# Graph attention layers, an iterated feed-forward and a routed expert layer

A Trainium2 kernel in Tile, and a series of changes to it. Each change is traced through the code, then its result is given.

Each `attention` call walks units of one destination chunk, one head and a few source blocks. For a unit, `step_of` (Activation, sometimes DVE) writes sign bytes into an `st` tile, DVE turns them with the edge mask into two masks, above and below, and `products` multiplies both with `vals` on the TensorEngine into the PSUM tiles `acc0` and `acc1`. `LEAD` and `LAG` set how many units the steps run ahead of the masking and the matmuls run behind it. Two generators are advanced between units: `close` finishes the previous head and stores its rows, and `make` converts, transposes and stores the sixteen mask pieces of the next chunk in `edges`, which `load_mask` reads back. `tc.manual_schedule` keeps Activation and DVE in code order, while the framework's tracked dependences and slot releases order everything else.

## The inputs

The reference program's inputs, by name, type and shape:

~~~text
x: float32 [4096, 256]
adj: int32 [4096, 4096]
L0_gnn_W: float32 [4, 256, 64]
L0_gnn_a1: float32 [4, 64]
L0_gnn_a2: float32 [4, 64]
L0_ffn_ln_w: float32 [256]
L0_ffn_ln_b: float32 [256]
L0_ffn_W: float32 [256, 256]
L0_ffn_b: float32 [256]
L1_gnn_t: float32 []
L1_gnn_W1: float32 [4, 256, 64]
L1_gnn_a1: float32 [4, 128]
L1_gnn_W2: float32 [4, 256, 64]
L1_gnn_a2: float32 [4, 128]
L1_ffn_router_w1: float32 [256, 128]
L1_ffn_router_b1: float32 [128]
L1_ffn_router_w2: float32 [128, 6]
L1_ffn_router_b2: float32 [6]
L1_ffn_expert_w1: float32 [6, 256, 256]
L1_ffn_expert_b1: float32 [6, 256]
L1_ffn_expert_w2: float32 [6, 256, 256]
L1_ffn_expert_b2: float32 [6, 256]
L1_ffn_expert_w3: float32 [6, 256, 256]
L1_ffn_expert_b3: float32 [6, 256]
~~~

## The kernel

This version passes the check below. Parts that the changes do not touch are left out, as marked.

~~~python
import functools
import math
from contextlib import ExitStack
import concourse.bass as bass
import concourse.tile as tile
from concourse import mybir
from concourse.masks import make_identity
from concourse._compat import with_exitstack
F32 = mybir.dt.float32
BF16 = mybir.dt.bfloat16
F16 = mybir.dt.float16
I32 = mybir.dt.int32
I8 = mybir.dt.int8
F8 = mybir.dt.float8e4
AF = mybir.ActivationFunctionType
OP = mybir.AluOpType
AX = mybir.AxisListType
PSUM = bass.MemoryType.PSUM
DRAM = bass.MemoryType.DRAM
P = 128
C = 256
KC = C // P
H = 4
D = C // H
E = 6
G = 4
EPS = 1e-5
LEAK = 0.2
ONE8 = float(0x38)
FFN_STEPS = 30
DV = D + 1
SCALE = 2.0**-4
LOW = 2.0**11
TINY = 1e-30
def bcast_rows(ap, n=P):
    return bass.AP(tensor=ap.tensor, offset=ap.offset, ap=[[0, n]] + [list(x) for x in ap.ap])
@with_exitstack
def gnn_ffn_kernel(ctx: ExitStack, tc: tile.TileContext, a: dict, out: bass.AP):
    nc = tc.nc
    x, adj = a["x"], a["adj"]
    N = x.shape[0]
    NT = N // P
    NG = NT // G
    GR = G * P
    NJ = NT // 2
    TR = 2 * P
    NJC = NT // 8
    const = ctx.enter_context(tc.tile_pool(name="const", bufs=1))
    keep = ctx.enter_context(tc.tile_pool(name="keep", bufs=1))
    stream = ctx.enter_context(tc.tile_pool(name="stream", bufs=4))
    dram = ctx.enter_context(tc.tile_pool(name="dram", bufs=1, space=DRAM))
    ident = const.tile([P, P], F32, name="ident")
    make_identity(nc, ident)
    mone = const.tile([P, 1], F32, name="mone")
    nc.gpsimd.memset(mone, -1.0)
    ones = const.tile([2 * H, P], F32, name="ones")
    nc.gpsimd.memset(ones, 1.0)
    lnscale = const.tile([P, 1], F32, name="lnscale")
    nc.gpsimd.memset(lnscale, math.log(SCALE * LOW))
    mhalf = const.tile([P, G], F32, name="mhalf")
    nc.gpsimd.memset(mhalf, -0.5)
    edges = dram.tile([NJC, G, P, 4, 8, TR], F8, name="edges")
    fd = dram.tile([2 * H, N], F32, name="fd")
    x1d = dram.tile([N, C], F32, name="x1d")
    x2d = dram.tile([N, C], F32, name="x2d")
    h1d = dram.tile([N, C], F32, name="h1d")
    x3d = dram.tile([N, C], F32, name="x3d")
    def rows_of(t, g):
        return t[g * GR : (g + 1) * GR, :].rearrange("(r p) c -> p r c", p=P)
    ahead = {}
    def rows_in():
        return stream.tile([P, G * C], F32, name="rows")
    def load_ahead(src, g, view=rows_of):
        t = rows_in().rearrange("p (r c) -> p r c", c=C)
        nc.sync.dma_start(t, view(src, g))
        ahead[g] = t
    def over_std(pool, src):
        st = pool.tile([P, G, 6], F32, name="ln_st")
        mv = pool.tile([P, G, 2], F32, name="ln_mv")
        for r in range(G):
            nc.vector.bn_stats(st[:, r, :], src[:, r, :])
        for r in range(G):
            nc.vector.bn_aggr(mv[:, r, :], st[:, r, :])
        rstd = pool.tile([P, G], F32, name="ln_rstd")
        nc.vector.tensor_scalar(rstd, mv[:, :, 1], EPS, None, op0=OP.add)
        nc.gpsimd.tensor_tensor(rstd, rstd, mhalf, OP.pow)
        return rstd, mv
    def transposed(psum, src, name="tp"):
        ps = psum.tile([P, KC, GR], F32, name=name)
        for k in range(KC):
            for r in range(G):
                nc.tensor.transpose(ps[:, k, r * P : (r + 1) * P], src[:, r, k * P : (k + 1) * P], ident)
        return ps
    mean = const.tile([P, P], F32, name="mean")
    nc.gpsimd.memset(mean, 1.0 / C)
    def weights(tag, W, a_src, a_dst, norm):
        w = keep.tile([P, KC, C + 2 * H], F32, name=f"{tag}_w")
        def load(pool):
            for k in range(KC):
                nc.scalar.dma_start(
                    w[:, k, :C].rearrange("p (h o) -> p h o", h=H),
                    W[:, k * P : (k + 1) * P, :].rearrange("h p o -> p h o"),
                )
            ab = pool.tile([P, 2, H, D], F32, name=f"{tag}_ab")
            nc.scalar.dma_start(ab[:, 0], bcast_rows(a_src))
            nc.scalar.dma_start(ab[:, 1], bcast_rows(a_dst))
            return ab
        def make(pool, small_ps, ab):
            prod = pool.tile([P, 2, H, D], F32, name="prod")
            for k in range(KC):
                wk = w[:, k, :C].rearrange("p (h o) -> p h o", h=H)
                for s in range(2):
                    nc.vector.tensor_tensor(prod[:, s], wk, ab[:, s], OP.mult)
                nc.vector.tensor_reduce(
                    w[:, k, C:].rearrange("p (s h) -> p s h", s=2), prod, axis=AX.X, op=OP.add
                )
            if norm:
                pt = small_ps()[:, : C + 2 * H]
                for k in range(KC):
                    nc.tensor.matmul(pt, mean, w[:, k, :], start=(k == 0), stop=(k == KC - 1))
                for k in range(KC):
                    nc.vector.tensor_tensor(w[:, k, :], w[:, k, :], pt, OP.subtract)
        return w, (load, make)
    def attention(tag, src, norm, w, others, chunks, first, ends, following):
        starts = [sum(chunks[:c]) for c in range(len(chunks))]
        CM = max(chunks)
        with ExitStack() as scope:
            lay = scope.enter_context(tc.tile_pool(name=f"{tag}_lay", bufs=1))
            vals = lay.tile([P, NT, H, 2, 2, DV], F16, name="vals")
            r = lay.tile([P, NT, H], F32, name="r")
            nf2 = lay.tile([P, NT, H], F32, name="nf2")
            hs = lay.tile([P, 1, H, DV], F32, name="hs")
            mask = scope.enter_context(tc.tile_pool(name=f"{tag}_mask", bufs=4))
            fpool = scope.enter_context(tc.tile_pool(name=f"{tag}_f", bufs=2))
            end = None if first else scope.enter_context(tc.tile_pool(name=f"{tag}_end", bufs=1))
            masks, f1b = {}, {}
            pieces = scope.enter_context(tc.tile_pool(name=f"{tag}_pieces", bufs=2)) if first else None
            def load_f1(c, h):
                n0, w = starts[c] * P, chunks[c] * P
                f1b[c, h] = fpool.tile([P, CM * P], F32, name="f1b")
                nc.sync.dma_start(f1b[c, h][:, :w], bcast_rows(fd[h, n0 : n0 + w]))
            def load_mask(c, g):
                m = masks[c, g] = mask.tile([P, 4, 8, TR], F8, name="m")
                nc.sync.dma_start(m, edges[c, g])
            arow, prow = {}, {}
            def load_piece(c, n):
                g, part = n // 4, n % 4
                i0 = c * CM * P + part * TR
                arow[n] = pieces.tile([P, 2, 8 * P], I32, name="rows_a", bufs=3)
                nc.sync.dma_start(
                    arow[n],
                    adj[i0 : i0 + TR, g * 8 * P : (g + 1) * 8 * P].rearrange("(p s) n -> p s n", s=2),
                )
            def to_bytes(n):
                prow[n] = pieces.tile([P, 8 * P, 2], I8, name="rows_p", bufs=2)
                nc.vector.tensor_scalar(
                    prow[n].rearrange("p n s -> p s n"), arow.pop(n), 0, ONE8, op0=OP.is_gt, op1=OP.mult
                )
            def turn(dst, n):
                nc.sync.dma_start_transpose(
                    dst.rearrange("p j n -> p (j n)").bitcast(BF16).rearrange("p (j n) -> p j n", j=8),
                    prow.pop(n).rearrange("p n s -> p (n s)").bitcast(BF16),
                )
            def first_masks(n):
                g, part = n // 4, n % 4
                if part == 0:
                    masks[0, g] = mask.tile([P, 4, 8, TR], F8, name="m")
                to_bytes(n)
                turn(masks[0, g][:, part], n)
                if part == 3:
                    nc.sync.dma_start(edges[0, g], masks[0, g])
            with ExitStack() as ps:
                prep = ps.enter_context(tc.tile_pool(name=f"{tag}_prep", bufs=1))
                work = ps.enter_context(tc.tile_pool(name=f"{tag}_pw", bufs=2))
                ps_h = ps.enter_context(tc.tile_pool(name=f"{tag}_pph", bufs=1, space=PSUM))
                ps_s = ps.enter_context(tc.tile_pool(name=f"{tag}_pps", bufs=1, space=PSUM))
                ps_m = ps.enter_context(tc.tile_pool(name=f"{tag}_ppm", bufs=1, space=PSUM))
                sums = ps_m.tile([P, C], F32, name="sums") if norm else None
                ps_t = ps.enter_context(tc.tile_pool(name=f"{tag}_ppt", bufs=1, space=PSUM))
                xs = None if norm else prep.tile([P, KC, NG], F32, name="xs")
                fs = prep.tile([P, NT, 2 * H], F32, name="fs")
                mb = prep.tile([P, 1, H], F32, name="mb")
                rows, xTs, halves, stds = {}, {}, {}, {}
                def small_ps():
                    return ps_s.tile([P, 512], F32, name="sp")
                def load(g):
                    if g in ahead:
                        rows[g] = ahead.pop(g)
                    else:
                        load_ahead(src, g)
                        rows[g] = ahead.pop(g)
                def columns(g):
# ... lines 193 to 196 left out
                    xT = xTs[g] = work.tile([P, KC, GR], F32, name="xT")
# ... lines 198 to 204 left out
                def greatest():
                    fm = prep.tile([P, 2 * H], F32, name="fm")
                    nc.vector.tensor_reduce(fm, fs[:, :G, :].rearrange("p t s -> p s t"), axis=AX.X, op=OP.max)
                    pt = small_ps()
                    nc.tensor.transpose(pt[: 2 * H, :P], fm, ident)
                    fx = prep.tile([2 * H, 1], F32, name="fx")
                    nc.vector.tensor_reduce(fx, pt[: 2 * H, :P], axis=AX.X, op=OP.max)
                    dm = prep.tile([2 * H, 2 * H], F32, name="dm")
                    nc.vector.tensor_scalar(dm, ident[: 2 * H, : 2 * H], fx, None, op0=OP.mult)
                    pt = small_ps()
                    nc.tensor.matmul(pt[:, : 2 * H], ones, dm, start=True, stop=True)
                    nc.vector.tensor_copy(mb[:, 0, :], pt[:, H : 2 * H])
                def products(g):
                    xT = xTs.pop(g)
                    phs = []
                    for i in range(G):
                        if i % 2 == 0:
                            phs.append(ps_h.tile([P, 2, 512], F32, name=f"ph{i // 2}"))
# ... lines 223 to 231 left out
                    hc = work.tile([P, G, C], F32, name="hc", bufs=1)
                    for i, ph in enumerate(phs):
                        t = g * G + 2 * i
                        f = ph[:, :, C : C + 2 * H]
                        if norm:
# ... lines 237 to 239 left out
                            )
                        else:
                            nc.vector.tensor_copy(fs[:, t : t + 2, :], f)
                        nc.scalar.copy(hc[:, 2 * i : 2 * i + 2, :], ph[:, :, :C])
                    if g == 0:
                        greatest()
                    gm = work.tile([P, G, H], F32, name="gm")
                    nc.vector.tensor_tensor(gm, fs[:, at, H:], mb.to_broadcast([P, G, H]), OP.subtract)
                    bd = work.tile([P, 2, G, H], F32, name="bd")
                    for part in range(2):
                        nc.scalar.activation(bd[:, part], gm, AF.Exp, bias=lnscale, scale=LEAK if part else 1.0)
                    pt = small_ps()
                    nc.tensor.transpose(
                        pt[: G * 2 * H, :P], fs[:, at, :].rearrange("p t s -> p (t s)"), ident
                    )
                    rows.pop(g)
                    if sums is not None:
                        for i in range(G):
                            nc.tensor.matmul(
                                sums,
                                stds[g][:, i : i + 1].to_broadcast([P, P]),
                                hc[:, i, :],
                                start=(g == 0 and i == 0),
                                stop=(g == NG - 1 and i == G - 1),
                            )
                    rt = work.tile([G * 2 * H, P], F32, name="rt")
# ... lines 266 to 268 left out
                    )
                    if (g + 1) * G == -(-chunks[0] // G) * G:
                        load_f1(0, 0)
                    b = bd
                    if norm:
                        b = work.tile([P, 2, G, H], F32, name="b")
                        nc.gpsimd.tensor_tensor(
                            b, bd, stds.pop(g)[:, None, :, None].to_broadcast([P, 2, G, H]), OP.mult
                        )
                    nc.gpsimd.tensor_scalar(nf2[:, at, :], fs[:, at, H:], -1.0, None, op0=OP.mult)
                    return hc, bd, b
                def upper(g, hc, bd, b):
                    at = slice(g * G, (g + 1) * G)
                    vs = []
                    for part in range(2):
                        v = halves[g, part] = work.tile([P, G, H, DV], F32, name="v", bufs=4)
                        nc.gpsimd.tensor_copy(v[:, :, :, D : D + 1], bd[:, part, :, :, None])
                        vs.append(v)
                    for part in range(2):
                        nc.vector.tensor_tensor(
                            vs[part][:, :, :, :D],
                            hc.rearrange("p i (h o) -> p i h o", h=H),
                            b[:, part, :, :, None].to_broadcast([P, G, H, D]),
                            OP.mult,
                        )
                    for part in range(2):
                        nc.scalar.activation(vals[:, at, :, part, 0, :], vs[part], AF.Copy, scale=1.0 / LOW)
                def lower(g):
                    at = slice(g * G, (g + 1) * G)
                    for part in range(2):
                        nc.vector.scalar_tensor_tensor(
                            vals[:, at, :, part, 1, :].rearrange("p t h c -> p (t h) c"),
                            vals[:, at, :, part, 0, :].rearrange("p t h c -> p (t h) c"),
                            -LOW,
                            halves.pop((g, part)).rearrange("p t h c -> p (t h) c"),
                            op0=OP.mult,
                            op1=OP.add,
                        )
                if first:
                    load_piece(0, 0)
                load(0)
                load(1)
                if first:
                    for n in (1, 2):
                        load_piece(0, n)
                if not first:
                    load_mask(0, 0)
                late = [functools.partial(make, prep, small_ps, get(prep)) for get, make in others]
                for g in range(NG + 2):
# ... lines 318 to 325 left out
                    if g < 2:
                        columns(g)
                    if g == 0 and late:
                        late.pop(0)()
                    if 1 <= g <= NG:
                        upper(g - 1, *now)
                    if first:
                        for n in range(2 * g, min(2 * g + 2, 16)):
                            first_masks(n)
                            if n + 3 < 16:
                                load_piece(0, n + 3)
                    elif g in (2, 4, 6):
                        load_mask(0, g // 2)
                    if g in (3, 5) and late:
                        late.pop(0)()
                nc.vector.tensor_tensor(r, fs[:, :, :H], mb.to_broadcast([P, NT, H]), OP.add)
                nc.scalar.activation(r, r, AF.Exp, scale=1.0 - LEAK)
                pt = sums
                if sums is None:
                    xt = prep.tile([P, KC], F32, name="xt")
                    nc.vector.tensor_reduce(xt, xs, axis=AX.X, op=OP.add)
                    xsb = prep.tile([P, KC, P], F32, name="xsb")
# ... lines 348 to 355 left out
            if first:
                end = scope.enter_context(tc.tile_pool(name=f"{tag}_end", bufs=1))
            work = scope.enter_context(tc.tile_pool(name=f"{tag}_work", bufs=2))
            ps_o = scope.enter_context(tc.tile_pool(name=f"{tag}_pso", bufs=1, space=PSUM))
            units = [(c, h, q) for c in range(len(chunks)) for h in range(H) for q in range(NJ)]
            steps, accs = {}, {}
            def step_of(at, s):
                if at >= len(units):
                    return
                c, h, q = units[at]
                if s == 0:
                    steps[at] = work.tile([P, 4, 2, TR], I8, name="st", bufs=4)
                out, f1, f2 = steps[at][:, :, s], f1b[c, h].rearrange("p (b n) -> p b n", n=TR), nf2[:, 2 * q + s, h : h + 1]
                if s == 1 and at % (6 if first and c + 1 < len(chunks) else 3) == 2:
                    nc.vector.tensor_scalar(out, f1, f2, -1.0, op0=OP.is_gt, op1=OP.mult)
                else:
                    nc.scalar.activation(out, f1, AF.Sign, bias=f2, scale=-1.0)
            def split(acc, n):
                return acc[:, :n, : 4 * DV].rearrange("p i (b s c) -> p i b s c", b=2, s=2)
            def lower_sums(i0, n, acc):
                lo = end.tile([P, 4, 2, DV], F32, name="lo", bufs=2)
                nc.scalar.activation(lo[:, :n], split(acc, n)[:, :, :, 1, :], AF.Copy, scale=1.0 / LOW)
                return lo
            def whole_sums(u, lo, i0, n, acc):
                nc.vector.tensor_tensor(
                    u[:, i0 : i0 + n], split(acc, n)[:, :, :, 0, :], lo[:, :n], OP.add
                )
            def close(c, h, u):
                nt, t0 = chunks[c], starts[c]
                begin, finish = ends
                more = begin(t0, nt, h, end)
# ... lines 387 to 389 left out
                )
                yield
                nc.vector.tensor_tensor(v[:, :nt], v[:, :nt], u[:, :nt, 1, :], OP.add)
                yield
                nc.vector.tensor_tensor(v[:, :nt], v[:, :nt], hs[:, :, h, :].to_broadcast([P, nt, DV]), OP.add)
                z = end.tile([P, CM, 1], F32, name="z", bufs=2)
                nc.vector.reciprocal(z[:, :nt], v[:, :nt, D : D + 1])
                yield
                o = v[:, :, :D]
                nc.vector.tensor_tensor(o[:, :nt], v[:, :nt, :D], z[:, :nt].to_broadcast([P, nt, D]), OP.mult)
                yield
                e = end.tile([P, CM, D], F32, name="e")
                nc.scalar.activation(e[:, :nt], o[:, :nt], AF.Exp)
                yield
                finish(t0, nt, h, o[:, :nt], e[:, :nt], more)
                yield
            todo = []
            def make(c):
                load_piece(c, 0)
                load_piece(c, 1)
                for n in range(16):
                    if n + 2 < 16:
                        load_piece(c, n + 2)
                    to_bytes(n)
                    yield
                    t = pieces.tile([P, 8, TR], F8, name="turned", bufs=3)
                    turn(t, n)
                    yield
                    yield
                    nc.sync.dma_start(edges[c, n // 4, :, n % 4], t)
                    yield
            LEAD, LAG = 2, 2
            pairs = {}
            def products(at, k):
                c, h, q = units[at]
                masked = pairs[at]
                for s in range(2):
                    j = 2 * q + s
                    v = vals[:, j, h].rearrange("p b s c -> p (b s c)")
                    i0, n, acc = accs[c, h][k]
                    for i in range(n):
                        at_i = (i0 + i) * P
                        rows = slice(at_i % TR, at_i % TR + P)
                        for part in range(2):
                            cols = slice(2 * part * DV, 2 * (part + 1) * DV)
                            nc.tensor.matmul(
                                acc[:, i, cols],
                                masked[part][:, at_i // TR, s, rows],
                                v[:, cols],
                                start=(j == 0 and part == 0),
                                stop=(j == NT - 1 and part == 1),
                                skip_group_check=True,
                            )
            def space(c, h, k):
                nt = chunks[c]
                n0 = 4 if nt > 6 else nt // 2
                i0, n = ((0, n0), (n0, nt - n0))[k]
                accs.setdefault((c, h), []).append(
                    (i0, n, ps_o.tile([P, (4, CM - 4)[k], 512], F32, name=f"acc{k}"))
                )
            closing, making = None, None
            with tc.manual_schedule(engines={mybir.EngineType.DVE, mybir.EngineType.Activation}):
                for at in range(LEAD):
                    for s in range(2):
                        step_of(at, s)
                for at in range(len(units) + LAG):
                    b = at - LAG
                    bc, bh, bq = units[b] if b >= 0 else (0, 0, -1)
                    before = units[b - 1][:2] if b > 0 and bq == 0 else None
                    if before:
                        u = end.tile([P, CM, 2, DV], F32, name="u")
                    if at < len(units):
                        c, h, q = units[at]
                        if q == 0 and h == 0 and first and c + 1 < len(chunks):
                            making = make(c + 1)
                        if q == 4 and at + NJ < len(units):
                            load_f1(*units[at + NJ - 4][:2])
                    los = []
                    for k in range(2):
                        if before:
                            los.append(lower_sums(*accs[before][k]))
                        step_of(at + LEAD, k)
                    if before:
                        whole_sums(u, los[0], *accs[before][0])
                    if at < len(units):
                        pairs[at] = [work.tile([P, 4, 2, TR], F8, name=f"m{part}", bufs=4) for part in range(2)]
                        whole, step, above, below = (
                            t.bitcast(I32).rearrange("p b s n -> p b (s n)")
                            for t in (
                                masks[c, q // 4][:, :, 2 * (q % 4) : 2 * (q % 4) + 2],
                                steps.pop(at),
                                *pairs[at],
                            )
                        )
                        nc.vector.tensor_tensor(above, step, whole, OP.bitwise_and)
                    if before:
                        whole_sums(u, los[1], *accs[before][1])
                        accs.pop(before)
                        closing = close(*before, u)
                    if at < len(units):
                        nc.vector.tensor_tensor(below, whole, above, OP.bitwise_xor)
                    if b >= 0:
                        for k in range(2):
                            if bq == 0:
                                space(bc, bh, k)
                            products(b, k)
                        pairs.pop(b)
                        if bh == H - 1 and bq % 4 == 3 and bc + 1 < len(chunks):
                            load_mask(bc + 1, bq // 4)
                        if bq in (1, 2, 3, 4, 6, 8) and closing is not None:
                            next(closing)
                    if making is not None:
                        next(making, None)
                    if at == len(units) - (8 if first else 4):
                        for g in range(3 if first else 2):
                            load_ahead(*following[:1], g, *following[1:])
            c, h, q = units[-1]
            u = end.tile([P, CM, 2, DV], F32, name="u")
            for k in range(2):
# ... lines 509 to 511 left out
    def to_rows(dst, src=None):
        def block(x, t, n, h):
            return x[t * P : (t + n) * P, h * D : (h + 1) * D].rearrange("(r p) d -> p r d", p=P)
        def begin(t, n, h, work):
            if src is not None:
                old = work.tile([P, 8, D], F32, name="old")
                nc.sync.dma_start(old[:, :n], block(src, t, n, h))
                return old[:, :n]
        def finish(t, n, h, u, e, old):
            if src is None:
                nc.vector.tensor_scalar(u, u, 0.0, -1.0, op0=OP.max, op1=OP.add)
            else:
                nc.vector.scalar_tensor_tensor(u, u, 0.0, old, op0=OP.max, op1=OP.add)
            nc.vector.scalar_tensor_tensor(e, e, 1.0, u, op0=OP.min, op1=OP.add)
            nc.sync.dma_start(block(dst, t, n, h), e)
# ... lines 527 to 529 left out
    for n in range(2):
        av = a[f"L1_gnn_a{n + 1}"]
        for got, to in zip(weights(f"g{n + 1}", a[f"L1_gnn_W{n + 1}"], av[:, :D], av[:, D:], not n), (gw, makers)):
            to.append(got)
    attention("g0", x, True, w0, [make, *makers], [8, 8, 8, 8], True, to_rows(x1d, x), [x1d])
    with ExitStack() as scope:
        one = scope.enter_context(tc.tile_pool(name="f_one", bufs=1))
        wT = one.tile([P, C], F32, name="wT")
        w16 = one.tile([P, 2, C], F16, name="w16")
        scale = one.tile([P, 2], F32, name="scale")
        under = one.tile([P, 2, G], F32, name="under")
        eps = one.tile([P, 2], F32, name="eps")
        nc.gpsimd.memset(eps[:, :1], EPS)
        nc.gpsimd.memset(eps[:, 1:], EPS * 1e-4)
        bias = one.tile([P, C], F32, name="bias")
        last = one.tile([P, C], F32, name="last")
        y = one.tile([P, NT, C], F32, name="y")
        work = scope.enter_context(tc.tile_pool(name="f_work", bufs=3))
        small = scope.enter_context(tc.tile_pool(name="f_small", bufs=6))
        x1 = {}
        def load(g):
            if g not in ahead:
                load_ahead(x1d, g)
            x1[g] = ahead.pop(g)
        measured, rates = {}, {}
        def measure(g):
            st = small.tile([P, G, 6], F32, name="x_st")
            mv = measured[g] = small.tile([P, G, 2], F32, name="x_mv")
            for r in range(G):
                nc.vector.bn_stats(st[:, r, :], x1[g][:, r, :])
            for r in range(G):
                nc.vector.bn_aggr(mv[:, r, :], st[:, r, :])
        def rate(g):
            mv = measured.pop(g)
            rs = small.tile([P, G], F32, name="x_rs")
            nc.scalar.activation(rs, mv[:, :, 1], AF.Identity, scale=1e-4, bias=eps[:, 1:])
            nc.gpsimd.tensor_tensor(rs, rs, mhalf, OP.pow)
            nm = small.tile([P, G], F32, name="x_nm")
            nc.gpsimd.tensor_tensor(nm, mv[:, :, 0], rs, OP.mult)
            nc.gpsimd.tensor_scalar(nm, nm, -1.0, None, op0=OP.mult)
            rates[g] = rs, nm
        def init(g):
            t = x1.pop(g)
            rs, nm = rates.pop(g)
            for r in range(G):
                nc.scalar.activation(
                    y[:, g * G + r, :], t[:, r, :], AF.Identity, scale=rs[:, r : r + 1], bias=nm[:, r : r + 1]
                )
        for g in range(4):
            load(g)
        with tc.tile_pool(name="f_prep", bufs=1) as prep, tc.tile_pool(name="f_pps", bufs=1, space=PSUM) as pps:
            ln = prep.tile([2 * KC, P], F32, name="ln")
            nc.scalar.dma_start(ln[:KC], a["L0_ffn_ln_w"].rearrange("(k p) -> k p", p=P))
            nc.scalar.dma_start(ln[KC:], a["L0_ffn_ln_b"].rearrange("(k p) -> k p", p=P))
            wr = prep.tile([P, KC, C], F32, name="wr")
# ... lines 585 to 591 left out
            ps = pps.tile([P, 2 * KC], F32, name="ps_ln")
            nc.tensor.transpose(ps, ln, ident[: 2 * KC, : 2 * KC])
            lnT = prep.tile([P, 2 * KC], F32, name="lnT")
            nc.vector.tensor_scalar(lnT, ps, 100.0, None, op0=OP.mult)
            lbb = prep.tile([P, KC, P], F32, name="lbb")
            nc.vector.tensor_copy(lbb, lnT[:, KC:, None].to_broadcast([P, KC, P]))
            ps = pps.tile([P, KC, C], F32, name="ps_w")
# ... lines 599 to 601 left out
            raw = prep.tile([P, KC, C], F32, name="raw")
            nc.vector.tensor_copy(raw, ps)
            ps = pps.tile([P, C], F32, name="ps_b")
# ... lines 605 to 610 left out
            ps = pps.tile([P, C], F32, name="ps_m")
# ... lines 612 to 615 left out
            sq = prep.tile([P, KC, C], F32, name="sq")
            nc.vector.tensor_tensor(sq, raw, raw, OP.mult)
            ps = pps.tile([P, C], F32, name="ps_m")
            for k in range(KC):
                nc.tensor.matmul(ps, mean, sq[:, k, :], start=(k == 0), stop=(k == KC - 1))
            far = prep.tile([P, 4], F32, name="far")
# ... lines 622 to 626 left out
            big = prep.tile([P, 2], F32, name="big")
# ... lines 628 to 633 left out
            bits = prep.tile([P, 2], I32, name="bits")
# ... lines 635 to 638 left out
            inv = prep.tile([P, 2], F32, name="inv")
# ... lines 640 to 651 left out
        ps_t = scope.enter_context(tc.tile_pool(name="f_pst", bufs=2, space=PSUM))
        ps_o = scope.enter_context(tc.tile_pool(name="f_pso", bufs=2, space=PSUM))
        th, zs, mvs, rs, zT, zT16, pos = {}, {}, {}, {}, {}, {}, {}
        units = FFN_STEPS * NG
        def slot(at):
            if 0 < at and at + 3 < NG:
# ... lines 658 to 661 left out
            elif NG // 2 <= g < NG:
                x1[g] = work.tile([P, G, C], F32, name="x1", bufs=NG - NG // 2)
                nc.sync.dma_start(x1[g], rows_of(x1d, g))
            u = at - 3
            if 0 <= u < units:
                z = zs.pop(u)
                pt = ps_t.tile([P, GR], F32, name="tp")
# ... lines 669 to 686 left out
            if 0 <= u < units:
                z = zs[u] = work.tile([P, G, C], F32, name="z")
                nc.scalar.activation(z, th.pop(u), AF.Silu, scale=0.01)
                z16 = work.tile([P, 2, G, P], F16, name="z16", bufs=4)
# ... lines 691 to 694 left out
                zT16[u] = work.tile([P, 2 * G, P], F16, name="zT16", bufs=4)
                nc.sync.dma_start_transpose(zT16[u], z16.rearrange("p s r c -> p (s r c)"))
            if at < units:
                g = at % NG
                th[at] = work.tile([P, G, C], F32, name="th", bufs=4)
                nc.scalar.activation(th[at], y[:, g * G : (g + 1) * G, :], AF.Tanh, scale=0.01)
                ins = nc.gpsimd.tensor_tensor(th[at], th[at], y[:, g * G : (g + 1) * G, :], OP.add)
                if lower is not None:
                    tc.add_manual_dep(
# ... lines 704 to 708 left out
            if 0 <= u < units:
                st = small.tile([P, G, 6], F32, name="z_st")
                mv = small.tile([P, G, 2], F32, name="z_mv")
# ... lines 712 to 717 left out
            if 0 <= u < units:
                zT[u] = work.tile([P, GR], F32, name="zT")
                nc.scalar.copy(zT[u], pt)
                rs[u] = small.tile([P, G], F32, name="z_rs")
# ... lines 722 to 731 left out
            if 0 <= u < units:
                src, src16 = zT.pop(u), zT16.pop(u)
                po = pos[u] = ps_o.tile([P, G, C], F32, name="po")
# ... lines 735 to 765 left out
    RH = a["L1_ffn_router_w1"].shape[1]
# ... lines 767 to 772 left out
    NB = 1 + 2 * KC * E
# ... lines 774 to 781 left out
    def runs_of(t, g):
        return t[g * GR : (g + 1) * GR, :].rearrange("(p r) c -> p r c", r=G)
# ... lines 784 to 795 left out
    with ExitStack() as scope:
        T = 2 * N // TR + E - 1
        T2 = 2 * T
        one = scope.enter_context(tc.tile_pool(name="m_one", bufs=1))
        bT = one.tile([P, NB], F32, name="bT")
        acc = one.tile([P, NT, C], F32, name="acc")
        ws = one.tile([P, 2, NT], F32, name="ws")
        bsel = one.tile([P, T, 2 * KC], F32, name="bsel")
        expert = one.tile([P, T], I32, name="expert")
        dest = one.tile([P, T2], I32, name="dest")
        source = one.tile([P, T2], I32, name="source")
        ew = [one.tile([P, E, KC, C], F32, name=f"ew{i}") for i in range(3)]
        b3 = one.tile([P, E, C], F32, name="b3")
        nd = dram.tile([N, C], F32, name="nd")
        yd = dram.tile([2 * N + T * TR, C], F32, name="yd")
        with ExitStack() as rs:
            work = rs.enter_context(tc.tile_pool(name="r_work", bufs=2))
            rone = rs.enter_context(tc.tile_pool(name="r_one", bufs=1))
            psum = rs.enter_context(tc.tile_pool(name="r_ps", bufs=1, space=PSUM))
            ps_t = rs.enter_context(tc.tile_pool(name="r_pst", bufs=2, space=PSUM))
            def bank(name):
                return psum.tile([P, 512], F32, name=name)
# ... lines 818 to 820 left out
            lg = rone.tile([P, NT, E], F32, name="lg")
            rows, stds, fTs, rhs = {}, {}, {}, {}
            for g in range(NG + 2):
# ... lines 824 to 828 left out
                if 2 <= g:
# ... lines 830 to 833 left out
                    rh = rhs[g - 2] = work.tile([RH, GR], F32, name="rh")
                    nc.scalar.activation(rh, ps[:RH], AF.Relu, bias=bT[:RH, 0:1])
                if 1 <= g <= NG:
# ... lines 837 to 839 left out
                    nmr = work.tile([P, G], F32, name="nmr")
                    nc.vector.scalar_tensor_tensor(nmr, mv[:, :, 0], -1.0, rstd, op0=OP.mult, op1=OP.mult)
                    n = work.tile([P, G, C], F32, name="n")
# ... lines 843 to 847 left out
                    fT = fTs[u] = work.tile([P, KC, GR], F32, name="fT")
# ... lines 849 to 869 left out
            def numbers(name, pattern, base, step, dtype=F32):
                shape = [P] + [n for _, n in pattern]
                ti = rone.tile(shape, I32, name=f"{name}_i")
                nc.gpsimd.iota(ti, pattern=[list(x) for x in pattern], base=base, channel_multiplier=step)
                tf = rone.tile(shape, dtype, name=name)
                nc.gpsimd.tensor_copy(tf, ti)
                return tf
            HB = NT // 2
# ... lines 878 to 880 left out
            code = rone.tile([P, 2, NT, 2], F16, name="code")
# ... lines 882 to 886 left out
            before = rone.tile([P, P], F32, name="before")
# ... lines 888 to 891 left out
            before16 = rone.tile([P, P], BF16, name="before16")
            nc.gpsimd.tensor_copy(before16, before)
            all16 = rone.tile([P, P], BF16, name="all16")
            nc.gpsimd.memset(all16, 1.0)
            def over(t, n=NT, m=E):
                return t[:, :, None].to_broadcast([P, n, m])
            def best(src, name):
                t = rone.tile([P, NT], F32, name=name)
                nc.vector.tensor_reduce(t, src, axis=AX.X, op=OP.max)
                return t
            nc.vector.tensor_tensor(lg, lg, over(best(lg, "lmax")), OP.subtract)
            nc.scalar.activation(lg, lg, AF.Exp)
            tot = rone.tile([P, NT], F32, name="tot")
# ... lines 905 to 907 left out
            order = rone.tile([P, NT, E], F32, name="order")
            for e in range(E):
                nc.gpsimd.memset(order[:, :, e : e + 1], float(E - e))
            hot = rone.tile([P, 2, NT, E], F32, name="hot")
# ... lines 912 to 920 left out
            any_ = rone.tile([P, E, NT], BF16, name="any")
            nc.vector.tensor_tensor(any_.rearrange("p e t -> p t e"), hot[:, 0], hot[:, 1], OP.add)
            upto = rone.tile([P, E, NT], BF16, name="upto")
            below = rone.tile([P, E, NT], BF16, name="below")
# ... lines 925 to 932 left out
            ends = rone.tile([P, 2, E], F32, name="ends")
            nc.vector.tensor_copy(ends, psb[:, : 2 * E].rearrange("p (s e) -> p s e", s=2))
            count = rone.tile([P, E], F32, name="count")
            nc.vector.tensor_tensor(count, ends[:, 1], ends[:, 0], OP.subtract)
            many = rone.tile([P, E, N // TR], F32, name="many")
# ... lines 938 to 945 left out
            tiles = rone.tile([P, E], F32, name="tiles")
            nc.vector.tensor_reduce(tiles, many, axis=AX.X, op=OP.add)
            first = rone.tile([P, E], F32, name="first")
            nc.vector.tensor_tensor_scan(first, tiles, tiles, 0.0, OP.add, OP.max)
            nc.vector.tensor_tensor(first, first, tiles, OP.subtract)
            shift = rone.tile([P, E], F32, name="shift")
            nc.vector.scalar_tensor_tensor(shift, first, float(TR), ends[:, 0], op0=OP.mult, op1=OP.subtract)
            at_ = rone.tile([P, E, NT], F32, name="at_")
# ... lines 954 to 956 left out
            mine = rone.tile([P, 2, NT, E], F32, name="mine")
            for i in range(2):
                nc.vector.tensor_tensor(mine[:, i], hot[:, i], at_.rearrange("p e t -> p t e"), OP.mult)
            pos = rone.tile([P, 2, NT], F32, name="pos")
            nc.vector.tensor_reduce(pos, mine, axis=AX.X, op=OP.add)
            posi = rone.tile([P, 2, NT], I32, name="posi")
            nc.vector.tensor_copy(posi, pos)
            nc.vector.tensor_scalar(posi, posi, 7, None, op0=OP.arith_shift_right)
            hi = rone.tile([P, 2, NT], F16, name="hi")
            nc.vector.tensor_copy(hi, posi)
            lo = rone.tile([P, 2, NT], F16, name="lo")
            nc.vector.scalar_tensor_tensor(lo, hi, -float(P), pos, op0=OP.mult, op1=OP.add)
            psi = bank("ps_r")
            for b in range(2 * NT // HB):
                i, t0 = b // 2, b % 2 * HB
                here = slice(t0, t0 + HB)
                ohl = work.tile([P, P, HB], F16, name="ohl")
# ... lines 974 to 976 left out
                ohh = work.tile([P, T2, HB], F32, name="ohh")
# ... lines 978 to 990 left out
            lst = rone.tile([P, T2, 2], F32, name="lst")
            nc.vector.tensor_copy(lst, psi[:, : 2 * T2].rearrange("p (n w) -> p n w", w=2))
            none = rone.tile([P, T2], F32, name="none")
            nc.vector.scalar_tensor_tensor(none, lst[:, :, 1], 0.0, place, op0=OP.is_equal, op1=OP.mult)
            df = rone.tile([P, T2], F32, name="df")
            nc.vector.scalar_tensor_tensor(df, lst[:, :, 1], float(GR), lst[:, :, 0], op0=OP.mult, op1=OP.add)
            nc.vector.scalar_tensor_tensor(df, df, -float(GR), none, op0=OP.add, op1=OP.add)
            sf = rone.tile([P, T2], F32, name="sf")
# ... lines 999 to 1002 left out
            seen = rone.tile([P, T, E - 1], F32, name="seen")
# ... lines 1004 to 1009 left out
            ex = rone.tile([P, T], F32, name="ex")
            nc.vector.tensor_reduce(ex, seen, axis=AX.X, op=OP.add)
            nc.vector.tensor_copy(expert, ex)
            ohe = rone.tile([P, T, E], F32, name="ohe")
# ... lines 1014 to 1016 left out
            sel = rone.tile([P, T, 2 * KC, E], F32, name="sel")
# ... lines 1018 to 1030 left out
        work = scope.enter_context(tc.tile_pool(name="m_work", bufs=3))
        ps_t = scope.enter_context(tc.tile_pool(name="m_pst", bufs=2, space=PSUM))
        ps_h = scope.enter_context(tc.tile_pool(name="m_psh", bufs=2, space=PSUM))
        ps_o = scope.enter_context(tc.tile_pool(name="m_pso", bufs=2, space=PSUM))
        rows, xT, hT, which, held = {}, {}, {}, {}, {}
        scatters = []
        def gather(i):
            rows[i] = work.tile([P, 2, C], F32, name="gx", bufs=4)
            for r in range(2):
                nc.gpsimd.indirect_dma_start(
                    out=rows[i][:, r, :],
                    out_offset=None,
                    in_=nd[:, :],
                    in_offset=bass.IndirectOffsetOnAxis(ap=source[:, 2 * i + r : 2 * i + r + 1], axis=0),
                )
        def turn(i):
            src = rows.pop(i)
            pt = ps_t.tile([P, KC, TR], F32, name="pt")
            for k in range(KC):
                for r in range(2):
                    nc.tensor.transpose(pt[:, k, r * P : (r + 1) * P], src[:, r, k * P : (k + 1) * P], ident)
            xT[i] = work.tile([P, KC, TR], F32, name="xT")
            nc.vector.tensor_copy(xT[i], pt)
        def fetch(i):
            which[i] = nc.values_load(
                expert[0:1, i : i + 1],
                engines=[mybir.EngineType.PE, mybir.EngineType.DVE, mybir.EngineType.Activation],
                min_val=0,
                max_val=E - 1,
                skip_runtime_bounds_check_because="a count of E - 1 comparisons",
            )
            held[i] = []
            for layer, copy in enumerate((nc.vector.tensor_copy, nc.scalar.copy)):
                held[i].append(work.tile([P, KC, C], F32, name=f"w{layer}"))
                copy(held[i][layer], ew[layer][:, bass.DynSlice(which[i], 1)].rearrange("p o k c -> p (o k) c"))
        def hidden(i, layer, src):
            ph = ps_h.tile([P, KC, TR], F32, name=f"ph{layer}")
# ... lines 1068 to 1077 left out
            hT[i] = work.tile([P, KC, TR], F32, name=f"h{layer}")
# ... lines 1079 to 1084 left out
        def result(i):
            src = hT.pop(i)
            po = ps_o.tile([P, 2, C], F32, name="po")
# ... lines 1088 to 1097 left out
            y = work.tile([P, 2, C], F32, name="ye")
# ... lines 1099 to 1132 left out
        def back(g, i):
            y = work.tile([P, G, C], F32, name="y", bufs=8)
            nc.sync.dma_start(y, runs_of(yd, i * NG + g))
            return y
# ... lines 1137 to 1148 left out
_INS = [
# ... lines 1150 to 1155 left out
def kernel(**inputs):
# ... lines 1157 to 1161 left out
    for name in _INS:
        v = _np.ascontiguousarray(inputs[name])
        arrays[f"in_{name}_dram"] = v
        args[name] = nc.dram_tensor(
            f"in_{name}_dram", v.shape, mybir.dt.from_np(v.dtype), kind="ExternalInput"
        ).ap()
    out = nc.dram_tensor("out_0_dram", arrays["in_x_dram"].shape, F32, kind="ExternalOutput").ap()
# ... lines 1169 to 1173 left out
~~~

## The check

Each version is built for the chip and then run in the instruction-level simulator with its race detector on. The run must end, and the outputs must be finite and agree with the reference within bounds. A version can fail by a data race (a PSUM bank conflict among them), a semaphore race, a deadlock, NaN or inf, wrong values, a read of memory that it has not written, or a refusal by the build. The simulator fills memory that was never written with NaN and refuses most reads of bytes that still belong to an earlier tile. Tile gives a tile its slot at its first write; tiles of one tag take their slots in the order in which the code first writes them, while other ready work may be reordered; a deadlock over slots is found when the kernel is built.

## Change 1, to the kernel above

~~~diff
--- before.py
+++ after.py
@@ -415,10 +415,8 @@
                     t = pieces.tile([P, 8, TR], F8, name="turned", bufs=3)
                     turn(t, n)
                     yield
-                    yield
                     nc.sync.dma_start(edges[c, n // 4, :, n % 4], t)
-                    yield
-            LEAD, LAG = 2, 2
+            LEAD, LAG = 1, 1
             pairs = {}
             def products(at, k):
                 c, h, q = units[at]
~~~

The change removes two of the four `yield` statements for each piece in `make` and lowers `LEAD` and `LAG` from 2 to 1. Two things are to be checked: whether every piece of `edges` for a chunk is written before the `load_mask` that reads it, and whether each `acc0` and `acc1` tile is drained by `lower_sums` and `whole_sums` before `space` takes its slot again.

With `NJ` 16 a chunk has 64 units, and `next(making, None)` runs once in each. `make` yields after `to_bytes(n)` and after `turn(t, n)`, so call 2n + 3 stores piece n and call 33 stores piece 15. The first `load_mask(bc + 1, bq // 4)` needs `bh == H - 1` and `bq` 3, which is unit 51, handled in iteration 52 after 52 calls. Every store therefore stands before every load in the code, and the tracked dependence on `edges` holds each load back for its pieces.

`acc0` and `acc1` have one slot each. In the iteration with `bq == 0`, both `lower_sums` and both `whole_sums` precede `space(bc, bh, k)`, and a slot is freed only after its last reader. Between the two `lower_sums`, `step_of(at + LEAD, 0)` takes the `st` slot of unit `at` - 3, whose `bitwise_and` ran three iterations earlier. Between the two `whole_sums`, `above` takes the slot of unit `at` - 4, whose matmuls belong to the finished head. No drain waits on the matmuls that wait for it.

Verdict: it passes the check.

Result: the version passed the check.

## Change 2, on top of change 1

~~~diff
--- before.py
+++ after.py
@@ -42,7 +42,8 @@
     NT = N // P
     NG = NT // G
     GR = G * P
-    NJ = NT // 2
+    JU = 4
+    NJ = NT // JU
     TR = 2 * P
     NJC = NT // 8
     const = ctx.enter_context(tc.tile_pool(name="const", bufs=1))
@@ -364,9 +365,11 @@
                     return
                 c, h, q = units[at]
                 if s == 0:
-                    steps[at] = work.tile([P, 4, 2, TR], I8, name="st", bufs=4)
-                out, f1, f2 = steps[at][:, :, s], f1b[c, h].rearrange("p (b n) -> p b n", n=TR), nf2[:, 2 * q + s, h : h + 1]
-                if s == 1 and at % (6 if first and c + 1 < len(chunks) else 3) == 2:
+                    steps[at] = work.tile([P, 4, JU, TR], I8, name="st", bufs=4)
+                out = steps[at][:, :, s]
+                f1 = f1b[c, h].rearrange("p (b n) -> p b n", n=TR)
+                f2 = nf2[:, JU * q + s, h : h + 1]
+                if s == JU - 1 and at % 5 < (2 if first and c + 1 < len(chunks) else 4):
                     nc.vector.tensor_scalar(out, f1, f2, -1.0, op0=OP.is_gt, op1=OP.mult)
                 else:
                     nc.scalar.activation(out, f1, AF.Sign, bias=f2, scale=-1.0)
@@ -421,8 +424,8 @@
             def products(at, k):
                 c, h, q = units[at]
                 masked = pairs[at]
-                for s in range(2):
-                    j = 2 * q + s
+                for s in range(JU):
+                    j = JU * q + s
                     v = vals[:, j, h].rearrange("p b s c -> p (b s c)")
                     i0, n, acc = accs[c, h][k]
                     for i in range(n):
@@ -448,7 +451,7 @@
             closing, making = None, None
             with tc.manual_schedule(engines={mybir.EngineType.DVE, mybir.EngineType.Activation}):
                 for at in range(LEAD):
-                    for s in range(2):
+                    for s in range(JU):
                         step_of(at, s)
                 for at in range(len(units) + LAG):
                     b = at - LAG
@@ -460,26 +463,23 @@
                         c, h, q = units[at]
                         if q == 0 and h == 0 and first and c + 1 < len(chunks):
                             making = make(c + 1)
-                        if q == 4 and at + NJ < len(units):
-                            load_f1(*units[at + NJ - 4][:2])
+                        if q == 2 and at + NJ < len(units):
+                            load_f1(*units[at + NJ - 2][:2])
                     los = []
                     for k in range(2):
                         if before:
                             los.append(lower_sums(*accs[before][k]))
-                        step_of(at + LEAD, k)
+                        for s in range(JU // 2):
+                            step_of(at + LEAD, k * JU // 2 + s)
                     if before:
                         whole_sums(u, los[0], *accs[before][0])
                     if at < len(units):
-                        pairs[at] = [work.tile([P, 4, 2, TR], F8, name=f"m{part}", bufs=4) for part in range(2)]
-                        whole, step, above, below = (
+                        pairs[at] = [steps.pop(at).bitcast(F8), work.tile([P, 4, JU, TR], F8, name="below", bufs=3)]
+                        whole, above, below = (
                             t.bitcast(I32).rearrange("p b s n -> p b (s n)")
-                            for t in (
-                                masks[c, q // 4][:, :, 2 * (q % 4) : 2 * (q % 4) + 2],
-                                steps.pop(at),
-                                *pairs[at],
-                            )
+                            for t in (masks[c, q * JU // 8][:, :, JU * q % 8 : JU * q % 8 + JU], *pairs[at])
                         )
-                        nc.vector.tensor_tensor(above, step, whole, OP.bitwise_and)
+                        nc.vector.tensor_tensor(above, above, whole, OP.bitwise_and)
                     if before:
                         whole_sums(u, los[1], *accs[before][1])
                         accs.pop(before)
@@ -492,13 +492,13 @@
                                 space(bc, bh, k)
                             products(b, k)
                         pairs.pop(b)
-                        if bh == H - 1 and bq % 4 == 3 and bc + 1 < len(chunks):
-                            load_mask(bc + 1, bq // 4)
-                        if bq in (1, 2, 3, 4, 6, 8) and closing is not None:
+                        if bh == H - 1 and bq % 2 == 1 and bc + 1 < len(chunks):
+                            load_mask(bc + 1, bq // 2)
+                        if 0 < bq < 7 and closing is not None:
                             next(closing)
                     if making is not None:
                         next(making, None)
-                    if at == len(units) - (8 if first else 4):
+                    if at == len(units) - (4 if first else 2):
                         for g in range(3 if first else 2):
                             load_ahead(*following[:1], g, *following[1:])
             c, h, q = units[-1]
~~~

The change makes a unit cover `JU = 4` source blocks, masks `st` in place, and retimes the loads and the advances of `closing` to eight units per head. Two things are to be checked: whether the four `st` slots cover each tile's life from `step_of` to `products`, and whether `make` issues its last write to `edges` before `making` is replaced and `load_mask` reads that group.

An `st` tile is first written one iteration before its unit, masked in its unit's iteration and last read by `products` one iteration later. With four slots, the tile of unit `at` + 1 takes the slot of unit `at` - 3, whose matmuls were issued in iteration `at` - 2. Where `bq == 0`, that unit still belongs to the previous head, so it waits for no `lower_sums` queued behind the `step_of`. The slots cover the life.

A chunk now has 4 × 8 = 32 units, so `making` gets 32 calls before `making = make(c + 1)` replaces it at the top of iteration 32. `make` yields after `to_bytes(n)` and after `turn(t, n)`, so call 2n + 3 stores piece n. Call 32 only turns piece 15, and its store would need call 33.

Groups 0, 1 and 2 are loaded in iterations 26, 28 and 30, with pieces up to 11, 12 and 13 stored. In iteration 32, `bq` 7 issues `load_mask(1, 3)` for pieces 12 to 15. The last quarter of what it reads was never written.

Verdict: it produces NaN or inf.

Result: the version produced NaN or inf.

~~~text
NonfiniteError: edges_79 has 262144 nan elements, 25%
~~~

## Change 3, on top of change 1

~~~diff
--- before.py
+++ after.py
@@ -42,7 +42,8 @@
     NT = N // P
     NG = NT // G
     GR = G * P
-    NJ = NT // 2
+    JU = 4
+    NJ = NT // JU
     TR = 2 * P
     NJC = NT // 8
     const = ctx.enter_context(tc.tile_pool(name="const", bufs=1))
@@ -364,9 +365,11 @@
                     return
                 c, h, q = units[at]
                 if s == 0:
-                    steps[at] = work.tile([P, 4, 2, TR], I8, name="st", bufs=4)
-                out, f1, f2 = steps[at][:, :, s], f1b[c, h].rearrange("p (b n) -> p b n", n=TR), nf2[:, 2 * q + s, h : h + 1]
-                if s == 1 and at % (6 if first and c + 1 < len(chunks) else 3) == 2:
+                    steps[at] = work.tile([P, 4, JU, TR], I8, name="st", bufs=4)
+                out = steps[at][:, :, s]
+                f1 = f1b[c, h].rearrange("p (b n) -> p b n", n=TR)
+                f2 = nf2[:, JU * q + s, h : h + 1]
+                if s == JU - 1 and at % 5 < (2 if first and c + 1 < len(chunks) else 4):
                     nc.vector.tensor_scalar(out, f1, f2, -1.0, op0=OP.is_gt, op1=OP.mult)
                 else:
                     nc.scalar.activation(out, f1, AF.Sign, bias=f2, scale=-1.0)
@@ -416,13 +419,14 @@
                     turn(t, n)
                     yield
                     nc.sync.dma_start(edges[c, n // 4, :, n % 4], t)
+                    yield
             LEAD, LAG = 1, 1
             pairs = {}
             def products(at, k):
                 c, h, q = units[at]
                 masked = pairs[at]
-                for s in range(2):
-                    j = 2 * q + s
+                for s in range(JU):
+                    j = JU * q + s
                     v = vals[:, j, h].rearrange("p b s c -> p (b s c)")
                     i0, n, acc = accs[c, h][k]
                     for i in range(n):
@@ -448,7 +452,7 @@
             closing, making = None, None
             with tc.manual_schedule(engines={mybir.EngineType.DVE, mybir.EngineType.Activation}):
                 for at in range(LEAD):
-                    for s in range(2):
+                    for s in range(JU):
                         step_of(at, s)
                 for at in range(len(units) + LAG):
                     b = at - LAG
@@ -460,26 +464,23 @@
                         c, h, q = units[at]
                         if q == 0 and h == 0 and first and c + 1 < len(chunks):
                             making = make(c + 1)
-                        if q == 4 and at + NJ < len(units):
-                            load_f1(*units[at + NJ - 4][:2])
+                        if q == 2 and at + NJ < len(units):
+                            load_f1(*units[at + NJ - 2][:2])
                     los = []
                     for k in range(2):
                         if before:
                             los.append(lower_sums(*accs[before][k]))
-                        step_of(at + LEAD, k)
+                        for s in range(JU // 2):
+                            step_of(at + LEAD, k * JU // 2 + s)
                     if before:
                         whole_sums(u, los[0], *accs[before][0])
                     if at < len(units):
-                        pairs[at] = [work.tile([P, 4, 2, TR], F8, name=f"m{part}", bufs=4) for part in range(2)]
-                        whole, step, above, below = (
+                        pairs[at] = [steps.pop(at).bitcast(F8), work.tile([P, 4, JU, TR], F8, name="below", bufs=3)]
+                        whole, above, below = (
                             t.bitcast(I32).rearrange("p b s n -> p b (s n)")
-                            for t in (
-                                masks[c, q // 4][:, :, 2 * (q % 4) : 2 * (q % 4) + 2],
-                                steps.pop(at),
-                                *pairs[at],
-                            )
+                            for t in (masks[c, q * JU // 8][:, :, JU * q % 8 : JU * q % 8 + JU], *pairs[at])
                         )
-                        nc.vector.tensor_tensor(above, step, whole, OP.bitwise_and)
+                        nc.vector.tensor_tensor(above, above, whole, OP.bitwise_and)
                     if before:
                         whole_sums(u, los[1], *accs[before][1])
                         accs.pop(before)
@@ -492,13 +493,13 @@
                                 space(bc, bh, k)
                             products(b, k)
                         pairs.pop(b)
-                        if bh == H - 1 and bq % 4 == 3 and bc + 1 < len(chunks):
-                            load_mask(bc + 1, bq // 4)
-                        if bq in (1, 2, 3, 4, 6, 8) and closing is not None:
+                        if bh == H - 1 and bq % 2 == 1 and bc + 1 < len(chunks):
+                            load_mask(bc + 1, bq // 2)
+                        if 0 < bq < 7 and closing is not None:
                             next(closing)
                     if making is not None:
                         next(making, None)
-                    if at == len(units) - (8 if first else 4):
+                    if at == len(units) - (4 if first else 2):
                         for g in range(3 if first else 2):
                             load_ahead(*following[:1], g, *following[1:])
             c, h, q = units[-1]
~~~

The change widens a unit to `JU = 4` source blocks, masks `st` in place, and adds a `yield` after the write to `edges` in `make`. Two things are to be checked: whether the units of one chunk advance `making` often enough to write all sixteen pieces of `edges`, and whether the in-place `bitwise_and` on `st` leaves `above` and `below` the values that `products` needs.

With `NJ` 8 a chunk has 4 × 8 = 32 units, and each advances `making` once before iteration 32 replaces it. `make` now yields three times for a piece: after `to_bytes(n)`, after `turn(t, n)` and after the store. Piece n is stored by call 3n + 3, so 32 calls store pieces 0 to 9, the last of them in call 30.

`load_mask(bc + 1, bq // 2)` is issued for the last head at `bq` 1, 3, 5 and 7, in iterations 26, 28, 30 and 32, ahead of that iteration's own call. Groups 0 and 1 need pieces 0 to 7, stored by call 24. Group 2 needs pieces 8 to 11 after 30 calls: 8 and 9 are there, 10 and 11 are not.

The masking is sound: `bitwise_and` overwrites step bytes that nothing reads again, and `below` is made from `whole` and the new `above`. The failure lies in the load of `edges[1, 2]`, half of whose bytes have never been written.

Verdict: it produces NaN or inf.

Result: the version produced NaN or inf.

~~~text
NonfiniteError: edges_79 has 524288 nan elements, 50%
~~~

## Change 4, on top of change 1

~~~diff
--- before.py
+++ after.py
@@ -42,7 +42,8 @@
     NT = N // P
     NG = NT // G
     GR = G * P
-    NJ = NT // 2
+    JU = 4
+    NJ = NT // JU
     TR = 2 * P
     NJC = NT // 8
     const = ctx.enter_context(tc.tile_pool(name="const", bufs=1))
@@ -364,9 +365,11 @@
                     return
                 c, h, q = units[at]
                 if s == 0:
-                    steps[at] = work.tile([P, 4, 2, TR], I8, name="st", bufs=4)
-                out, f1, f2 = steps[at][:, :, s], f1b[c, h].rearrange("p (b n) -> p b n", n=TR), nf2[:, 2 * q + s, h : h + 1]
-                if s == 1 and at % (6 if first and c + 1 < len(chunks) else 3) == 2:
+                    steps[at] = work.tile([P, 4, JU, TR], I8, name="st", bufs=4)
+                out = steps[at][:, :, s]
+                f1 = f1b[c, h].rearrange("p (b n) -> p b n", n=TR)
+                f2 = nf2[:, JU * q + s, h : h + 1]
+                if s == JU - 1 and at % 5 < (2 if first and c + 1 < len(chunks) else 4):
                     nc.vector.tensor_scalar(out, f1, f2, -1.0, op0=OP.is_gt, op1=OP.mult)
                 else:
                     nc.scalar.activation(out, f1, AF.Sign, bias=f2, scale=-1.0)
@@ -411,18 +414,18 @@
                     if n + 2 < 16:
                         load_piece(c, n + 2)
                     to_bytes(n)
-                    yield
                     t = pieces.tile([P, 8, TR], F8, name="turned", bufs=3)
                     turn(t, n)
                     yield
                     nc.sync.dma_start(edges[c, n // 4, :, n % 4], t)
+                    yield
             LEAD, LAG = 1, 1
             pairs = {}
             def products(at, k):
                 c, h, q = units[at]
                 masked = pairs[at]
-                for s in range(2):
-                    j = 2 * q + s
+                for s in range(JU):
+                    j = JU * q + s
                     v = vals[:, j, h].rearrange("p b s c -> p (b s c)")
                     i0, n, acc = accs[c, h][k]
                     for i in range(n):
@@ -448,7 +451,7 @@
             closing, making = None, None
             with tc.manual_schedule(engines={mybir.EngineType.DVE, mybir.EngineType.Activation}):
                 for at in range(LEAD):
-                    for s in range(2):
+                    for s in range(JU):
                         step_of(at, s)
                 for at in range(len(units) + LAG):
                     b = at - LAG
@@ -460,26 +463,23 @@
                         c, h, q = units[at]
                         if q == 0 and h == 0 and first and c + 1 < len(chunks):
                             making = make(c + 1)
-                        if q == 4 and at + NJ < len(units):
-                            load_f1(*units[at + NJ - 4][:2])
+                        if q == 2 and at + NJ < len(units):
+                            load_f1(*units[at + NJ - 2][:2])
                     los = []
                     for k in range(2):
                         if before:
                             los.append(lower_sums(*accs[before][k]))
-                        step_of(at + LEAD, k)
+                        for s in range(JU // 2):
+                            step_of(at + LEAD, k * JU // 2 + s)
                     if before:
                         whole_sums(u, los[0], *accs[before][0])
                     if at < len(units):
-                        pairs[at] = [work.tile([P, 4, 2, TR], F8, name=f"m{part}", bufs=4) for part in range(2)]
-                        whole, step, above, below = (
+                        pairs[at] = [steps.pop(at).bitcast(F8), work.tile([P, 4, JU, TR], F8, name="below", bufs=3)]
+                        whole, above, below = (
                             t.bitcast(I32).rearrange("p b s n -> p b (s n)")
-                            for t in (
-                                masks[c, q // 4][:, :, 2 * (q % 4) : 2 * (q % 4) + 2],
-                                steps.pop(at),
-                                *pairs[at],
-                            )
+                            for t in (masks[c, q * JU // 8][:, :, JU * q % 8 : JU * q % 8 + JU], *pairs[at])
                         )
-                        nc.vector.tensor_tensor(above, step, whole, OP.bitwise_and)
+                        nc.vector.tensor_tensor(above, above, whole, OP.bitwise_and)
                     if before:
                         whole_sums(u, los[1], *accs[before][1])
                         accs.pop(before)
@@ -492,13 +492,13 @@
                                 space(bc, bh, k)
                             products(b, k)
                         pairs.pop(b)
-                        if bh == H - 1 and bq % 4 == 3 and bc + 1 < len(chunks):
-                            load_mask(bc + 1, bq // 4)
-                        if bq in (1, 2, 3, 4, 6, 8) and closing is not None:
+                        if bh == H - 1 and bq % 2 == 1 and bc + 1 < len(chunks):
+                            load_mask(bc + 1, bq // 2)
+                        if 0 < bq < 7 and closing is not None:
                             next(closing)
                     if making is not None:
                         next(making, None)
-                    if at == len(units) - (8 if first else 4):
+                    if at == len(units) - (4 if first else 2):
                         for g in range(3 if first else 2):
                             load_ahead(*following[:1], g, *following[1:])
             c, h, q = units[-1]
~~~

The change widens a unit to `JU = 4` source blocks, masks `st` in place, and moves a `yield` in `make` from before `turn` to after the `edges` write. Two things are to be checked: whether the in-place `bitwise_and` on `st` leaves `below` and `products` correct operands, and whether all sixteen pieces of `edges` are written before `making` is replaced and `load_mask` reads them.

`step_of` writes the bytes 0x01, 0x00 or 0xFF, and a mask byte is 0 or `ONE8`, 0x38. The AND keeps 0x38 under 0xFF and leaves 0 otherwise. The Trainium skill, page "DVE: scalar operands, raw-bit mode, write accounting and state across instructions", states that AND and XOR are exact on the 32-bit lane. Nothing reads the raw step afterwards: `below` is `whole` XOR `above`, the remaining edges, and `products` takes its masks from `pairs`. Unit `at` + 1 takes the `st` slot of unit `at` - 3 and `below` of unit `at` that of `at` - 3. At a head change both old units belong to the drained head, so no wait closes on itself.

A chunk's 32 units give `making` 32 calls. The yields stand after `turn(t, n)` and after the store, so call 2n + 2 stores piece n, and call 32 stores piece 15. The loads stand in iterations 26, 28, 30 and 32, after pieces up to 12, 13, 14 and 15. They need 3, 7, 11 and 15, so each group is whole. `closing` is advanced for `bq` 1 to 6, six calls, and the sixth passes the fifth yield and runs `finish`.

Verdict: it passes the check.

Result: the version passed the check.

## Change 5, on top of change 4

~~~diff
--- before.py
+++ after.py
@@ -469,8 +469,7 @@
                     for k in range(2):
                         if before:
                             los.append(lower_sums(*accs[before][k]))
-                        for s in range(JU // 2):
-                            step_of(at + LEAD, k * JU // 2 + s)
+                        step_of(at + LEAD, k)
                     if before:
                         whole_sums(u, los[0], *accs[before][0])
                     if at < len(units):
~~~

The change replaces the inner loop over `JU // 2` calls of `step_of` in the main loop with the single call `step_of(at + LEAD, k)`. Two things are to be checked: whether every `st` tile has all `JU` of its slices written before the `bitwise_and` reads it, and whether the Activation and DVE orders around `lower_sums` and `whole_sums` let each `st` slot be freed in time.

An `st` tile is `[P, 4, JU, TR]` with `JU` 4, and one `step_of` call writes the single slice `steps[at][:, :, s]`. The prologue still loops over `range(JU)`, so unit 0 is complete. For every later unit the main loop makes only the calls `step_of(at + LEAD, k)` with `k` 0 and 1. Iteration 0 thus writes slices 0 and 1 of unit 1, and nothing writes slices 2 and 3.

On Activation the order is `lower_sums`, slice 0, `lower_sums`, slice 1. The slot comes from unit `at` - 3, whose matmuls were issued in iteration `at` - 2, so slots are freed in time and the order does no harm.

In iteration 1, `nc.vector.tensor_tensor(above, above, whole, OP.bitwise_and)` reads unit 1 as `p b (s n)`, all 4096 bytes of each partition. Of these 2048 were never written, and they lie in space reused from the preparation pools closed before `work` was opened. DVE reads bytes that still belong to earlier tiles.

Verdict: it reads memory that it has not written, or goes out of bounds.

Result: the version read memory that it had not written, or went out of bounds.

~~~text
RuntimeError: Attempt to read data for sbuf tensor st_844 (id: 164) accessed memory that's potentially conflicting with
  - v_759 (line 285, id: 152)
  - v_810 (line 285, id: 162)
~~~

## Change 6, on top of change 4

~~~diff
--- before.py
+++ after.py
@@ -424,8 +424,8 @@
             def products(at, k):
                 c, h, q = units[at]
                 masked = pairs[at]
-                for s in range(JU):
-                    j = JU * q + s
+                for s in range(2):
+                    j = 2 * q + s
                     v = vals[:, j, h].rearrange("p b s c -> p (b s c)")
                     i0, n, acc = accs[c, h][k]
                     for i in range(n):
@@ -451,7 +451,7 @@
             closing, making = None, None
             with tc.manual_schedule(engines={mybir.EngineType.DVE, mybir.EngineType.Activation}):
                 for at in range(LEAD):
-                    for s in range(JU):
+                    for s in range(2):
                         step_of(at, s)
                 for at in range(len(units) + LAG):
                     b = at - LAG
~~~

The change makes `products` loop over two values of `s` with `j = 2 * q + s`, and makes the prologue call `step_of` for two values of `s`. Two things are to be checked: whether `products` pairs every block `j` up to `NT - 1` of `vals` with its own slice of `masked`, and whether the first `st` tile is wholly written before the `bitwise_and` reads it.

`NJ` is 8, so `q` ends at 7 and `j = 2 * q + s` with `s` below 2 ends at 15. Blocks 16 to 31 of `vals` are never used. The mask slice `s` of a unit stands for block 4q + s, because `step_of` uses `nf2[:, JU * q + s, h : h + 1]`. From `q` 1 on, block 2 therefore meets the mask of block 4, and so on. The sums would be wrong.

`LEAD` is 1, so the prologue covers unit 0 alone, with `step_of(0, 0)` and `step_of(0, 1)`. The main loop starts at `step_of(at + LEAD, ...)`, unit 1, and never returns to unit 0. Its `st` tile has `JU` = 4 slices, of which 2 and 3 stay unwritten.

In iteration 0 the DVE `bitwise_and` reads the whole tile through `p b (s n)`. Half of those bytes are still those of earlier tiles in space that the preparation pools gave back. The matmuls of unit 0 come in iteration 1 and need this result, so the unwritten read is met before the wrong pairing.

Verdict: it reads memory that it has not written, or goes out of bounds.

Result: the version read memory that it had not written, or went out of bounds.

~~~text
RuntimeError: Attempt to read data for sbuf tensor st_839 (id: 163) accessed memory that's potentially conflicting with
  - xT_648 (line 198, id: 131)
  - xT_723 (line 198, id: 146)
~~~
